# A change to a kernel

A Trainium2 kernel in raw Bass. Each change is traced through the code before it is run; then its result is given, and at the end why.

## The inputs

From the reference program:

~~~python
kernel_name = 'mk_conv_seq_d1_conv_nchw256_r2_f9725c'
_drawn_inputs = setup_inputs
def setup_inputs(seed: int=0):
    np.random.seed(seed)
    _w = jnp.asarray
    def _rec_inputs():
        import jax
        import jax.numpy as jnp
        _gk = jax.random.key(seed)
        x = -0.0002928 + 1 * jax.random.normal(jax.random.fold_in(_gk, 1), (4, 128, 32, 32), jnp.float32)
        return x
    x = _rec_inputs()
    def _L0_conv_setup():
        import jax, jax.numpy as jnp
        import numpy as np
        DIM = 128
        GROUPS = 32
        EPS = 1e-06
        key = jax.random.key(seed)
        ks = jax.random.split(key, 7)
        B, C, H, W = (4, DIM, 32, 32)
        s = 1.0 / np.sqrt(C)
        return {'x': jax.random.normal(ks[0], (B, C, H, W), dtype=jnp.float32), 'gamma': jnp.ones((C,), dtype=jnp.float32), 'beta': jnp.zeros((C,), dtype=jnp.float32), 'w_qkv': jax.random.normal(ks[1], (3 * C, C), dtype=jnp.float32) * s, 'b_qkv': jnp.zeros((3 * C,), dtype=jnp.float32), 'w_proj': jax.random.normal(ks[2], (C, C), dtype=jnp.float32) * s, 'b_proj': jnp.zeros((C,), dtype=jnp.float32)}
    _L0_conv_all = _L0_conv_setup()
    _L0_conv_in = {k: v for k, v in _L0_conv_all.items() if k in ('gamma', 'beta', 'w_qkv', 'b_qkv', 'w_proj', 'b_proj')}
    del _L0_conv_all
    return {'x': x, 'L0_conv_gamma': _L0_conv_in['gamma'], 'L0_conv_beta': _L0_conv_in['beta'], 'L0_conv_w_qkv': _L0_conv_in['w_qkv'], 'L0_conv_b_qkv': _L0_conv_in['b_qkv'], 'L0_conv_w_proj': _L0_conv_in['w_proj'], 'L0_conv_b_proj': _L0_conv_in['b_proj']}
def setup_inputs(seed=0):
    import zlib
    import numpy as np
    out = dict(_drawn_inputs(seed))
    spreads = {'L0_conv_gamma': (1.0, 0.2),
     'L0_conv_beta': (0.0, 0.1),
     'L0_conv_b_qkv': (0.0, 0.1),
     'L0_conv_b_proj': (0.0, 0.1)}
    factors = {}
    for name, (base, spread) in spreads.items():
        noise = np.random.default_rng([zlib.crc32(name.encode()), seed]).standard_normal(out[name].shape)
        drawn = base * np.exp(spread * noise) if base else spread * noise
        out[name] = jnp.asarray(drawn.astype(out[name].dtype))
    for name, factor in factors.items():
        out[name] = (out[name] * factor).astype(out[name].dtype)
    return out
~~~

## The kernel

This version passes the check below. Lines that stand in the diff are not repeated here, as marked.

~~~python
from contextlib import ExitStack
import math
import concourse.bass as bass
from concourse import mybir
ALU = mybir.AluOpType
ACT = mybir.ActivationFunctionType
# ... lines 7 to 13 stand in the diff
GROUP = 4
EPS = 1e-6
HALF = 512
TILES = N // P
CT = HALF // P
G = B * TILES
SLOTS = 2
RING = 4
PT_RING = 6
LAG = 4
Z_BOUND = math.sqrt(GROUP * N)
# ... lines 25 to 33 stand in the diff
    x_d = x.rearrange("b c h w -> b c (h w)")
    out_d = out.rearrange("b c h w -> b c (h w)")
    col = lambda v: v.rearrange("(c a) -> c a", a=1)
    with ExitStack() as ctx:
        def sb(name, shape, dt=F32):
            return ctx.enter_context(nc.sbuf_tensor(name, shape, dt))
        def pb(name, shape, dt=F32):
            return ctx.enter_context(nc.psum_tensor(name, shape, dt))
        def sem(name):
            return ctx.enter_context(nc.semaphore(name))
        x_sb = sb("x_sb", [P, B * N])
        wqkv_sb = sb("wqkv_sb", [P, 3, P])
        wp_sb = sb("wp_sb", [P, P])
        gamma_c = sb("gamma_c", [P, 1])
        gamma_row = sb("gamma_row", [P, P])
        beta_c = sb("beta_c", [P, 1])
        bq_c = sb("bq_c", [P, 1])
        bv_c = sb("bv_c", [P, 1])
# ... lines 52 to 57 stand in the diff
        group_sum = sb("group_sum", [P, P // GROUP])
        minus_half = sb("minus_half", [P, 1])
        wpT = sb("wpT", [P, P])
        a_raw = sb("a_raw", [P, P])
        w_raw = sb("w_raw", [P, P])
        a_mat = sb("a_mat", [P, P])
        w_mat = sb("w_mat", [P, P])
        c_raw = sb("c_raw", [P, 1])
        c_abs = sb("c_abs", [P, 1])
        ct = sb("ct", [P, 1])
        bo = sb("bo", [P, 1])
        a_rowmax = sb("a_rowmax", [P, 1])
        a_max = sb("a_max", [P, 4])
        w_max = sb("w_max", [P, 4])
        a_inv = sb("a_inv", [P, 1])
        w_inv = sb("w_inv", [P, 1])
        a_hi = sb("a_hi", [P, P], F16)
        a_lo = sb("a_lo", [P, P], F16)
        w_hi = sb("w_hi", [P, P], F16)
        w_lo = sb("w_lo", [P, P], F16)
        esc = sb("esc", [P, 1])
        neg_esc = sb("neg_esc", [P, 1])
        bn = sb("bn", [P, B, 2, 6])
        bn_seen = sb("bn_seen", [P, 2])
        chan_mv = sb("chan_mv", [P, B, 2])
        dev = sb("dev", [P, B])
        var_in = sb("var_in", [P, B])
        neg_mean = sb("neg_mean", [P, B])
        var_eps = sb("var_eps", [P, B])
        rstd = sb("rstd", [P, B])
        z32 = sb("z32", [P, N])
        z_hi = sb("z_hi", [P, B * N], F16)
        z_lo = sb("z_lo", [P, B * N], F16)
        t_hi = sb("t_hi", [P, B * N], F16)
        t_lo = sb("t_lo", [P, B * N], F16)
        v_hi = sb("v_hi", [P, B * N], F16)
        v_lo = sb("v_lo", [P, B * N], F16)
        row_max = sb("row_max", [P, G])
        exp_bias = sb("exp_bias", [P, G])
        row_sum = sb("row_sum", [P, G])
        rinv = sb("rinv", [P, G])
        probs = sb("probs", [P, RING, N])
        p_hl = sb("p_hl", [P, RING, 2, N], F16)
        ptT = sb("ptT", [P, PT_RING, 2, TILES, P], F16)
        oT_sb = sb("oT_sb", [P, 2, P])
        out_sb = sb("out_sb", [P, B * N])
        scores = pb("scores", [P, SLOTS, N])
# ... lines 105 to 113 stand in the diff
        consts = sem("consts")
        const_dve = sem("const_dve")
        const_warm = sem("const_warm")
        a_psum = sem("a_psum")
        c_psum = sem("c_psum")
        wpT_psum = sem("wpT_psum")
        w_psum = sem("w_psum")
        bo_psum = sem("bo_psum")
# ... lines 122 to 127 stand in the diff
        amax_all = sem("amax_all")
        amax_safe = sem("amax_safe")
        ainv_ready = sem("ainv_ready")
        ahi_ready = sem("ahi_ready")
        a_ready = sem("a_ready")
        wpT_ready = sem("wpT_ready")
        wraw_ready = sem("wraw_ready")
        wmat_ready = sem("wmat_ready")
        wmax_ready = sem("wmax_ready")
        wmax_all = sem("wmax_all")
        wmax_safe = sem("wmax_safe")
        winv_ready = sem("winv_ready")
        whi_ready = sem("whi_ready")
        w_ready = sem("w_ready")
        bn_done = sem("bn_done")
        chan_ready = sem("chan_ready")
        mean_psum = sem("mean_psum")
        dev_ready = sem("dev_ready")
        var_ready = sem("var_ready")
        var_psum = sem("var_psum")
        mean_ready = sem("mean_ready")
        vareps_ready = sem("vareps_ready")
        rstd_ready = sem("rstd_ready")
        z_ready = sem("z_ready")
        zhi_ready = sem("zhi_ready")
        zlo_ready = sem("zlo_ready")
        t_psum = sem("t_psum")
        thi_ready = sem("thi_ready")
        tlo_ready = sem("tlo_ready")
        v_psum = sem("v_psum")
        vhi_ready = sem("vhi_ready")
        vlo_ready = sem("vlo_ready")
        scores_ready = sem("scores_ready")
        max_ready = sem("max_ready")
        bias_ready = sem("bias_ready")
        exp_ready = sem("exp_ready")
        phi_ready = sem("phi_ready")
        plo_ready = sem("plo_ready")
        hi_transposed = [sem(f"hi_transposed{i}") for i in range(RING)]
        lo_transposed = [sem(f"lo_transposed{i}") for i in range(RING)]
        pv_ready = sem("pv_ready")
        rinv_ready = sem("rinv_ready")
        oT_ready = sem("oT_ready")
# ... lines 171 to 176 stand in the diff
        block = ctx.enter_context(nc.Block())
        @block.sync
        def _(sp):
# ... lines 180 to 188 stand in the diff
                sp.dma_start(out_d[b, :, s * P:(s + tiles) * P],
                             out_sb[:, first * P:(first + tiles) * P]).then_inc(stored, 16)
            for g in range(G):
                wait(sp, pv_ready, g - PT_RING + 1)
                sp.wait_ge(phi_ready, g + 1)
                sp.dma_start(ptT[:, g % PT_RING, 0], p_hl[:, g % RING, 0], transpose=True
                             ).then_inc(hi_transposed[g % RING], 16)
                sp.wait_ge(plo_ready, g + 1)
                sp.dma_start(ptT[:, g % PT_RING, 1], p_hl[:, g % RING, 1], transpose=True
                             ).then_inc(lo_transposed[g % RING], 16)
                done = g - LAG - CT
                if done >= 0 and done % CT == 0:
                    store(done, CT)
            for first in range(G - 2 * CT, G - CT, CT):
                store(first, CT)
            store(G - CT, CT - 1)
            store(G - 1, 1)
# ... lines 206 to 211 stand in the diff
                                    pattern=[[-1, P]], channel_multiplier=1).then_inc(consts, 1)
            pool.dma_start(beta_c[:], col(beta)).then_inc(c_loaded, 16)
            pool.dma_start(bq_c[:], col(b_qkv[0:P])).then_inc(c_loaded, 16)
            pool.dma_start(bv_c[:], col(b_qkv[2 * P:3 * P])).then_inc(o_loaded, 16)
            pool.dma_start(bp_c[:], col(b_proj)).then_inc(o_loaded, 16)
            def power(b):
                pool.wait_ge(vareps_ready, b + 1)
                nc.gpsimd.tensor_tensor(rstd[:, b:b + 1], var_eps[:, b:b + 1], minus_half[:], ALU.pow
                                        ).then_inc(rstd_ready, 1)
            def normalise(b, half):
                pool.wait_ge(rstd_ready, b + 1)
                pool.wait_ge(zlo_ready, b * 2)
                cols = slice(half * HALF, (half + 1) * HALF)
                nc.gpsimd.tensor_scalar(z32[:, cols], x_sb[:, b * N + half * HALF:b * N + (half + 1) * HALF],
                                        neg_mean[:, b:b + 1], rstd[:, b:b + 1], ALU.add, ALU.mult
                                        ).then_inc(z_ready, 1)
            def z_high(b, half):
                cols = slice(half * HALF, (half + 1) * HALF)
                pool.wait_ge(z_ready, b * 2 + half + 1)
                nc.gpsimd.tensor_copy(z_hi[:, b * N + half * HALF:b * N + (half + 1) * HALF], z32[:, cols]
                                      ).then_inc(zhi_ready, 1)
            def z_low(b, half):
                to = slice(b * N + half * HALF, b * N + (half + 1) * HALF)
                pool.wait_ge(zhi_ready, b * 2 + half + 1)
                nc.gpsimd.tensor_tensor(z_lo[:, to], z32[:, half * HALF:(half + 1) * HALF], z_hi[:, to],
                                        ALU.subtract).then_inc(zlo_ready, 1)
            def p_low(g):
                pool.wait_ge(phi_ready, g + 1)
                wait(pool, lo_transposed[g % RING], 16 * (g // RING))
                nc.gpsimd.tensor_tensor(p_hl[:, g % RING, 1], probs[:, g % RING], p_hl[:, g % RING, 0],
# ... lines 242 to 284 stand in the diff
                act.wait_ge(v_psum, b * 2 + half + 1)
# ... lines 286 to 291 stand in the diff
                                     scale=esc[:], accum_out=row_sum[:, g:g + 1]).then_inc(exp_ready, 1)
            def p_high(g):
# ... lines 294 to 310 stand in the diff
                if g == 0:
                    t_high(0, 1)
# ... lines 313 to 327 stand in the diff
                    dve.wait_ge(bn_done, b * 2 + 2)
                    nc.vector.tensor_copy(bn_seen[:], bn[:, b, :, 0])
# ... lines 330 to 356 stand in the diff
                cols = slice(b * N + half * HALF, b * N + (half + 1) * HALF)
                nc.vector.scalar_tensor_tensor(out=t_lo[:, cols], in0=misc[:, half], scalar=ct[:], in1=t_hi[:, cols],
                                               op0=ALU.add, op1=ALU.subtract).then_inc(tlo_ready, 1)
            def v_low(b, half):
                dve.wait_ge(vhi_ready, b * 2 + half + 1)
                cols = slice(b * N + half * HALF, b * N + (half + 1) * HALF)
                nc.vector.tensor_tensor(v_lo[:, cols], misc[:, half], v_hi[:, cols], ALU.subtract
                                        ).then_inc(vlo_ready, 1)
            def maxima(g):
                dve.wait_ge(scores_ready, g + 1)
                nc.vector.tensor_reduce(row_max[:, g:g + 1], scores[:, g % SLOTS], AX_X, ALU.max
                                        ).then_inc(max_ready, 1)
                dve.wait_ge(max_ready, g + 1)
                nc.vector.tensor_scalar(exp_bias[:, g:g + 1], row_max[:, g:g + 1], neg_esc[:],
                                        LOG2_P * math.log(2.0), ALU.mult, ALU.add).then_inc(bias_ready, 1)
            def inverse_sum(g):
                dve.wait_ge(exp_ready, g + 1)
                nc.vector.reciprocal(rinv[:, g:g + 1], row_sum[:, g:g + 1]).then_inc(rinv_ready, 1)
            def scale_output(g):
                dve.wait_ge(pv_ready, g + 1)
                dve.wait_ge(rinv_ready, g + 1)
                wait(dve, turned, g - 1)
                nc.vector.tensor_scalar(oT_sb[:, g % 2], o_ps[:, g % 2, 0:P], rinv[:, g:g + 1], w_max[:, 2:3],
                                        ALU.mult, ALU.mult).then_inc(oT_ready, 1)
            def add_input(g):
                dve.wait_ge(turned, g + 1)
                cols = slice(g * P, (g + 1) * P)
# ... lines 384 to 401 stand in the diff
            dve.wait_ge(cabs_ready, 1)
# ... lines 403 to 419 stand in the diff
                cols = slice(half * HALF, (half + 1) * HALF)
                nc.vector.tensor_tensor(z_lo[:, cols], z32[:, cols], z_hi[:, cols], ALU.subtract
# ... lines 422 to 461 stand in the diff
                if done >= 0:
                    scale_output(done)
                if g < G:
                    maxima(g)
                if done >= 0:
                    add_input(done)
# ... lines 468 to 494 stand in the diff
                cols = slice(b * N + half * HALF, b * N + (half + 1) * HALF)
                nc.tensor.matmul(misc[:, half], a_hi[:], z_hi[:, cols], start=True, stop=False)
                nc.tensor.matmul(misc[:, half], a_hi[:], z_lo[:, cols], start=False, stop=False)
                nc.tensor.matmul(misc[:, half], a_lo[:], z_hi[:, cols], start=False, stop=True).then_inc(t_psum, 1)
            def v_products(b, half):
                for k in range(CT):
                    first = b * N + (half * CT + k) * P
                    cols = slice(first, first + P)
                    dst = misc[:, half, k * P:(k + 1) * P]
                    nc.tensor.matmul(dst, z_hi[:, cols], w_hi[:], start=True, stop=False)
                    nc.tensor.matmul(dst, z_hi[:, cols], w_lo[:], start=False, stop=False)
                    last = nc.tensor.matmul(dst, z_lo[:, cols], w_hi[:], start=False, stop=True)
                last.then_inc(v_psum, 1)
            def score_tile(g):
                b, s = divmod(g, TILES)
                pe.wait_ge(tlo_ready, b * 2 + s // CT + 1)
                wait(pe, exp_ready, g - SLOTS + 1)
                if s == 0:
                    pe.wait_ge(zlo_ready, b * 2 + 2)
                rows = slice(g * P, (g + 1) * P)
                for half in range(2):
                    cols = slice(b * N + half * HALF, b * N + (half + 1) * HALF)
                    dst = scores[:, g % SLOTS, half * HALF:(half + 1) * HALF]
                    nc.tensor.matmul(dst, t_hi[:, rows], z_hi[:, cols], start=True, stop=False)
                    nc.tensor.matmul(dst, t_hi[:, rows], z_lo[:, cols], start=False, stop=False)
                    last = nc.tensor.matmul(dst, t_lo[:, rows], z_hi[:, cols], start=False, stop=True)
                last.then_inc(scores_ready, 1)
            def values(g):
                b = g // TILES
                pe.wait_ge(hi_transposed[g % RING], 16 * (g // RING + 1))
                wait(pe, out_ready, g - 1)
                pe.wait_ge(vlo_ready, b * 2 + 2)
                dst = o_ps[:, g % 2, 0:P]
                for k in range(TILES):
                    keys = slice(b * N + k * P, b * N + (k + 1) * P)
                    hi = ptT[:, g % PT_RING, 0, k]
                    nc.tensor.matmul(dst, hi, v_hi[:, keys], start=(k == 0), stop=False)
                    nc.tensor.matmul(dst, hi, v_lo[:, keys], start=False, stop=False)
                pe.wait_ge(lo_transposed[g % RING], 16 * (g // RING + 1))
                for k in range(TILES):
                    keys = slice(b * N + k * P, b * N + (k + 1) * P)
                    last = nc.tensor.matmul(dst, ptT[:, g % PT_RING, 1, k], v_hi[:, keys], start=False,
                                            stop=(k == TILES - 1))
                last.then_inc(pv_ready, 1)
# ... lines 539 to 609 stand in the diff
    import numpy as _np
    import concourse.bacc as _bacc
    from concourse import mybir as _mybir
    from concourse.bass_utils import run_bass_kernel_spmd as _run
    nc = _bacc.Bacc("TRN2", target_bir_lowering=False, num_devices=1)
    arrays, args = {}, []
    for name in _INS:
        a = _np.ascontiguousarray(inputs[name])
        arrays[f"in_{name}_dram"] = a
        args.append(nc.dram_tensor(f"in_{name}_dram", a.shape, _mybir.dt.from_np(a.dtype), kind="ExternalInput").ap())
    shape, dtype = _OUT
    out = nc.dram_tensor("out_0_dram", shape, _mybir.dt.from_np(_np.dtype(dtype)), kind="ExternalOutput").ap()
    attention_block(nc, *args, out)
    r = _run(nc, [arrays], core_ids=[0])
    return r.results[0]["out_0_dram"]
~~~

## The check

Each version is built for the chip and then run in the instruction-level simulator with its race detector on. The run must end, and the outputs must be finite and agree with the reference within bounds. A version can fail by a data race, a semaphore race, a deadlock, NaN or inf, wrong values, a read of memory that it has not written, or a refusal by the build. The simulator fills memory that was never written with NaN and refuses most reads of bytes that still belong to an earlier tile.

## Change 1, to the kernel above

~~~diff
--- before.py
+++ after.py
@@ -7,7 +7,6 @@
 F32 = mybir.dt.float32
 F16 = mybir.dt.float16
 AX_X = mybir.AxisListType.X
-RMAX = bass.bass_isa.ReduceOp.max
 P = 128
 B = 4
 N = 1024
@@ -25,9 +24,7 @@
 T_MAX = 2.0
 C_PER_A = P * Z_BOUND
 V_MAX = 4.0
-WARM_UP = 8
-WARM_GAP = 2
-W_LOADS = 3
+WARM_UP = 4
 TINY = 1e-30
 LOG2_P = 10
 def attention_block(nc, x, gamma, beta, w_qkv, b_qkv, w_proj, b_proj, out):
@@ -52,6 +49,9 @@
         bp_c = sb("bp_c", [P, 1])
         ident32 = sb("ident32", [P, P])
         ones16 = sb("ones16", [P, P], F16)
+        ones32 = sb("ones32", [P, P])
+        a_diag = sb("a_diag", [P, P])
+        w_diag = sb("w_diag", [P, P])
         warm = sb("warm", [P, HALF], F16)
         zero32 = sb("zero32", [P, P])
         group_avg = sb("group_avg", [P, P])
@@ -105,9 +105,11 @@
         o_ps = pb("o_ps", [P, 2, HALF])
         misc = pb("misc", [P, 2, HALF])
         x_first = [sem("x_first0"), sem("x_first1")]
-        x_rest = sem("x_rest")
-        wqkv_loaded = sem("wqkv_loaded")
-        w_loaded = sem("w_loaded")
+        x_rest = [sem(f"x_rest{b}") for b in range(1, B)]
+        wqk_loaded = sem("wqk_loaded")
+        wvp_loaded = sem("wvp_loaded")
+        gcol_loaded = sem("gcol_loaded")
+        grow_loaded = sem("grow_loaded")
         c_loaded = sem("c_loaded")
         o_loaded = sem("o_loaded")
         zeroed = sem("zeroed")
@@ -122,6 +124,10 @@
         araw_ready = sem("araw_ready")
         amat_ready = sem("amat_ready")
         amax_row = sem("amax_row")
+        adiag_ready = sem("adiag_ready")
+        wdiag_ready = sem("wdiag_ready")
+        amax_psum = sem("amax_psum")
+        wmax_psum = sem("wmax_psum")
         craw_ready = sem("craw_ready")
         cabs_ready = sem("cabs_ready")
         amax_ready = sem("amax_ready")
@@ -171,6 +177,9 @@
         turned = sem("turned")
         out_ready = sem("out_ready")
         stored = sem("stored")
+        def stat(b, which):
+            at = 2 * P + 2 * b + which
+            return o_ps[:, 0, at:at + 1]
         def wait(eng, s, value):
             if value > 0:
                 eng.wait_ge(s, value)
@@ -180,9 +189,11 @@
             for half in range(2):
                 cols = slice(half * HALF, (half + 1) * HALF)
                 sp.dma_start(x_sb[:, cols], x_d[0, :, cols]).then_inc(x_first[half], 16)
-            sp.wait_ge(w_loaded, 16 * W_LOADS)
+            sp.wait_ge(wqk_loaded, 16)
+            sp.wait_ge(gcol_loaded, 16)
+            sp.wait_ge(grow_loaded, 16)
             for b in range(1, B):
-                sp.dma_start(x_sb[:, b * N:(b + 1) * N], x_d[b]).then_inc(x_rest, 16)
+                sp.dma_start(x_sb[:, b * N:(b + 1) * N], x_d[b]).then_inc(x_rest[b - 1], 16)
             def store(first, tiles):
                 b, s = divmod(first, TILES)
                 sp.wait_ge(out_ready, first + tiles)
@@ -206,6 +217,7 @@
             sp.wait_ge(stored, 16 * (G // CT + 1))
         @block.gpsimd
         def _(pool):
+            pool.dma_start(gamma_c[:], col(gamma)).then_inc(gcol_loaded, 16)
             nc.gpsimd.memset(zero32[:], 0.0).then_inc(zeroed, 1)
             pool.wait_ge(zeroed, 1)
             nc.gpsimd.affine_select(out=ident32[:], in_=zero32[:], compare_op=ALU.not_equal, fill=1.0, base=0,
@@ -242,43 +254,41 @@
                                         ALU.subtract).then_inc(plo_ready, 1)
             pool.wait_ge(const_dve, 2)
             power(0)
-            pool.wait_ge(amax_ready, 1)
-            nc.gpsimd.partition_all_reduce(a_max[:, 1:2], a_max[:, 0:1], P, RMAX).then_inc(amax_all, 1)
-            power(1)
-            pool.wait_ge(wmax_ready, 1)
-            nc.gpsimd.partition_all_reduce(w_max[:, 1:2], w_max[:, 0:1], P, RMAX).then_inc(wmax_all, 1)
-            for half in range(2):
-                normalise(1, half)
-            for half in range(2):
-                z_high(1, half)
-            for half in range(2):
-                z_low(1, half)
             for g in range(G):
                 b, s = divmod(g, TILES)
                 p_low(g)
-                if b + 2 < B:
-                    if s == 4:
-                        power(b + 2)
-                    if s in (5, 6):
-                        normalise(b + 2, s - 5)
-                    if s == 7:
-                        z_high(b + 2, 0)
+                if g == 1:
+                    power(1)
+                    normalise(1, 0)
+                    normalise(1, 1)
+                if g in (3, 4):
+                    z_low(1, g - 3)
+                if s == 7 and b + 2 < B:
+                    power(b + 2)
+                    normalise(b + 2, 0)
                 if b >= 1 and b + 1 < B:
                     if s == 0:
-                        z_high(b + 1, 1)
-                    if s in (1, 2):
-                        z_low(b + 1, s - 1)
+                        normalise(b + 1, 1)
+                    if s in (1, 3):
+                        z_high(b + 1, s // 2)
+                    if s in (2, 4):
+                        z_low(b + 1, s // 2 - 1)
         @block.scalar
         def _(act):
-            act.dma_start(wqkv_sb[:], w_qkv.rearrange("(t o) c -> o t c", t=3)).then_inc(wqkv_loaded, 16)
-            act.dma_start(wp_sb[:], w_proj).then_inc(w_loaded, 16)
+            w_d = w_qkv.rearrange("(t o) c -> o t c", t=3)
+            act.dma_start(wqkv_sb[:, 0:2], w_d[:, 0:2]).then_inc(wqk_loaded, 16)
             act.dma_start(gamma_row[:], gamma.rearrange("(a c) -> a c", a=1).broadcast_to([P, P])
-                          ).then_inc(w_loaded, 16)
-            act.dma_start(gamma_c[:], col(gamma)).then_inc(w_loaded, 16)
+                          ).then_inc(grow_loaded, 16)
+            act.dma_start(wqkv_sb[:, 2], w_d[:, 2]).then_inc(wvp_loaded, 16)
+            act.dma_start(wp_sb[:], w_proj).then_inc(wvp_loaded, 16)
+            def z_high(b, half):
+                act.wait_ge(z_ready, b * 2 + half + 1)
+                nc.scalar.activation(z_hi[:, b * N + half * HALF:b * N + (half + 1) * HALF],
+                                     z32[:, half * HALF:(half + 1) * HALF], ACT.Copy).then_inc(zhi_ready, 1)
             def t_high(b, half):
                 act.wait_ge(t_psum, b * 2 + half + 1)
                 if b == 0 and half == 0:
-                    act.wait_ge(a_ready, 5)
+                    act.wait_ge(a_ready, 2)
                 nc.scalar.activation(t_hi[:, b * N + half * HALF:b * N + (half + 1) * HALF], misc[:, half],
                                      ACT.Identity, bias=ct[:]).then_inc(thi_ready, 1)
             def v_high(b, half):
@@ -286,6 +296,8 @@
                 nc.scalar.activation(v_hi[:, b * N + half * HALF:b * N + (half + 1) * HALF], misc[:, half],
                                      ACT.Copy).then_inc(vhi_ready, 1)
             def exponentials(g):
+                if g == 0:
+                    act.wait_ge(a_ready, 4)
                 act.wait_ge(bias_ready, g + 1)
                 wait(act, plo_ready, g - RING + 1)
                 nc.scalar.activation(probs[:, g % RING], scores[:, g % SLOTS], ACT.Exp, bias=exp_bias[:, g:g + 1],
@@ -294,17 +306,15 @@
                 act.wait_ge(exp_ready, g + 1)
                 wait(act, hi_transposed[g % RING], 16 * (g // RING))
                 nc.scalar.activation(p_hl[:, g % RING, 0], probs[:, g % RING], ACT.Copy).then_inc(phi_ready, 1)
-            act.wait_ge(amat_ready, 1)
+            act.wait_ge(a_psum, 1)
             nc.scalar.activation(a_raw[:], scores[:, 0, 0:P], ACT.Copy).then_inc(araw_ready, 1)
             act.wait_ge(wpT_psum, 1)
             nc.scalar.activation(wpT[:], scores[:, 1, 0:P], ACT.Copy).then_inc(wpT_ready, 1)
-            for half in range(2):
-                act.wait_ge(z_ready, half + 1)
-                nc.scalar.activation(z_hi[:, half * HALF:(half + 1) * HALF], z32[:, half * HALF:(half + 1) * HALF],
-                                     ACT.Copy).then_inc(zhi_ready, 1)
+            z_high(0, 0)
+            z_high(0, 1)
+            act.wait_ge(w_psum, 1)
+            nc.scalar.activation(w_raw[:], scores[:, 1, HALF:HALF + P], ACT.Copy).then_inc(wraw_ready, 1)
             t_high(0, 0)
-            act.wait_ge(wmat_ready, 1)
-            nc.scalar.activation(w_raw[:], scores[:, 1, HALF:HALF + P], ACT.Copy).then_inc(wraw_ready, 1)
             for g in range(G):
                 b, s = divmod(g, TILES)
                 exponentials(g)
@@ -313,15 +323,17 @@
                 p_high(g)
                 if s in (1, 2):
                     v_high(b, s - 1)
-                if s in (5, 6) and b + 1 < B:
-                    t_high(b + 1, s - 5)
+                if g in (3, 4):
+                    z_high(1, g - 3)
+                if s in (6, 7) and b + 1 < B:
+                    t_high(b + 1, s - 6)
         @block.vector
         def _(dve):
             def channel_stats(b, half):
                 if b == 0:
                     dve.wait_ge(x_first[half], 16)
                 else:
-                    dve.wait_ge(x_rest, 16 * (B - 1))
+                    dve.wait_ge(x_rest[b - 1], 16)
                 nc.vector.bn_stats(bn[:, b, half, :], x_sb[:, b * N + half * HALF:b * N + (half + 1) * HALF]
                                    ).then_inc(bn_done, 1)
                 if half == 1:
@@ -330,27 +342,28 @@
                     nc.vector.bn_aggr(chan_mv[:, b], bn[:, b].rearrange("p a f -> p (a f)")).then_inc(chan_ready, 1)
             nc.vector.memset(minus_half[:], -0.5).then_inc(const_dve, 1)
             nc.vector.memset(ones16[:], 1.0).then_inc(const_dve, 1)
+            nc.vector.memset(ones32[:], 1.0).then_inc(const_dve, 1)
             nc.vector.memset(warm[:], 0.0).then_inc(const_warm, 1)
             dve.wait_ge(consts, 1)
             nc.vector.tensor_reduce(group_sum[:], ident32[:].rearrange("p (g j) -> p g j", j=GROUP),
                                     AX_X, ALU.add).then_inc(const_dve, 1)
-            dve.wait_ge(const_dve, 3)
+            dve.wait_ge(const_dve, 4)
             nc.vector.tensor_scalar(group_avg[:].rearrange("p (g j) -> p g j", j=GROUP),
                                     group_sum[:].unsqueeze(2).broadcast_to([P, P // GROUP, GROUP]),
                                     1.0 / GROUP, None, ALU.mult).then_inc(const_dve, 1)
             def group_mean(b):
                 dve.wait_ge(mean_psum, b + 1)
                 dve.wait_ge(chan_ready, b + 1)
-                nc.vector.tensor_scalar(dev[:, b:b + 1], chan_mv[:, b, 0:1], misc[:, 0, 0:1], None, ALU.subtract
+                nc.vector.tensor_scalar(dev[:, b:b + 1], chan_mv[:, b, 0:1], stat(b, 0), None, ALU.subtract
                                         ).then_inc(dev_ready, 1)
-                nc.vector.tensor_scalar(neg_mean[:, b:b + 1], misc[:, 0, 0:1], -1.0, None, ALU.mult
+                nc.vector.tensor_scalar(neg_mean[:, b:b + 1], stat(b, 0), -1.0, None, ALU.mult
                                         ).then_inc(mean_ready, 1)
                 dve.wait_ge(dev_ready, b + 1)
                 nc.vector.tensor_scalar(var_in[:, b:b + 1], dev[:, b:b + 1], dev[:, b:b + 1], chan_mv[:, b, 1:2],
                                         ALU.mult, ALU.add).then_inc(var_ready, 1)
             def group_var(b):
                 dve.wait_ge(var_psum, b + 1)
-                nc.vector.tensor_scalar(var_eps[:, b:b + 1], misc[:, 1, 0:1], EPS, None, ALU.add
+                nc.vector.tensor_scalar(var_eps[:, b:b + 1], stat(b, 1), EPS, None, ALU.add
                                         ).then_inc(vareps_ready, 1)
             def t_low(b, half):
                 dve.wait_ge(thi_ready, b * 2 + half + 1)
@@ -384,18 +397,19 @@
                 nc.vector.scalar_tensor_tensor(out=out_sb[:, cols], in0=o_ps[:, g % 2, P:2 * P], scalar=bo[:],
                                                in1=x_sb[:, cols], op0=ALU.add, op1=ALU.add).then_inc(out_ready, 1)
             channel_stats(0, 0)
-            channel_stats(0, 1)
-            dve.wait_ge(w_loaded, 16 * W_LOADS)
+            dve.wait_ge(gcol_loaded, 16)
+            dve.wait_ge(grow_loaded, 16)
             dve.wait_ge(a_psum, 1)
             nc.vector.scalar_tensor_tensor(out=a_mat[:], in0=scores[:, 0, 0:P], scalar=gamma_c[:],
                                            in1=gamma_row[:], op0=ALU.mult, op1=ALU.mult).then_inc(amat_ready, 1)
+            channel_stats(0, 1)
             dve.wait_ge(amat_ready, 1)
             nc.vector.tensor_reduce(a_rowmax[:], a_mat[:], AX_X, ALU.max, apply_absolute_value=True
                                     ).then_inc(amax_row, 1)
-            group_mean(0)
             dve.wait_ge(c_psum, 1)
             nc.vector.tensor_scalar(c_raw[:], scores[:, 0, HALF:HALF + 1], gamma_c[:], None, ALU.mult
                                     ).then_inc(craw_ready, 1)
+            group_mean(0)
             dve.wait_ge(craw_ready, 1)
             nc.vector.tensor_reduce(c_abs[:], c_raw[:], AX_X, ALU.max, apply_absolute_value=True
                                     ).then_inc(cabs_ready, 1)
@@ -403,17 +417,28 @@
             dve.wait_ge(amax_row, 1)
             nc.vector.scalar_tensor_tensor(out=a_max[:, 0:1], in0=c_abs[:], scalar=1.0 / C_PER_A, in1=a_rowmax[:],
                                            op0=ALU.mult, op1=ALU.max).then_inc(amax_ready, 1)
+            dve.wait_ge(amax_ready, 1)
+            nc.vector.tensor_scalar(a_diag[:], ident32[:], a_max[:, 0:1], None, ALU.mult).then_inc(adiag_ready, 1)
             group_var(0)
+            dve.wait_ge(amax_psum, 1)
+            nc.vector.tensor_reduce(a_max[:, 1:2], o_ps[:, 1, 0:P], AX_X, ALU.max).then_inc(amax_all, 1)
             dve.wait_ge(rstd_ready, 1)
             dve.wait_ge(mean_ready, 1)
             for half in range(2):
                 cols = slice(half * HALF, (half + 1) * HALF)
                 nc.vector.tensor_scalar(z32[:, cols], x_sb[:, cols], neg_mean[:, 0:1], rstd[:, 0:1],
                                         ALU.add, ALU.mult).then_inc(z_ready, 1)
-            channel_stats(1, 0)
-            channel_stats(1, 1)
-            group_mean(1)
-            group_var(1)
+            dve.wait_ge(amax_all, 1)
+            nc.vector.tensor_scalar(a_max[:, 2:3], a_max[:, 1:2], 1.0 / T_MAX, TINY, ALU.mult, ALU.max
+                                    ).then_inc(amax_safe, 1)
+            dve.wait_ge(amax_safe, 1)
+            nc.vector.reciprocal(a_inv[:], a_max[:, 2:3]).then_inc(ainv_ready, 1)
+            dve.wait_ge(ainv_ready, 1)
+            nc.vector.tensor_scalar(a_hi[:], a_mat[:], a_inv[:], None, ALU.mult).then_inc(ahi_ready, 1)
+            nc.vector.tensor_scalar(ct[:], c_raw[:], a_inv[:], None, ALU.mult).then_inc(a_ready, 1)
+            dve.wait_ge(ahi_ready, 1)
+            nc.vector.scalar_tensor_tensor(out=a_lo[:], in0=a_mat[:], scalar=a_inv[:], in1=a_hi[:],
+                                           op0=ALU.mult, op1=ALU.subtract).then_inc(a_ready, 1)
             def z_low_first(half):
                 dve.wait_ge(z_ready, half + 1)
                 dve.wait_ge(zhi_ready, half + 1)
@@ -422,40 +447,35 @@
                                         ).then_inc(zlo_ready, 1)
             z_low_first(0)
             z_low_first(1)
-            dve.wait_ge(amax_all, 1)
-            nc.vector.tensor_scalar(a_max[:, 2:3], a_max[:, 1:2], 1.0 / T_MAX, TINY, ALU.mult, ALU.max
-                                    ).then_inc(amax_safe, 1)
-            dve.wait_ge(amax_safe, 1)
-            nc.vector.reciprocal(a_inv[:], a_max[:, 2:3]).then_inc(ainv_ready, 1)
             nc.vector.tensor_scalar(esc[:], a_max[:, 2:3], 1.0 / math.sqrt(P), None, ALU.mult).then_inc(a_ready, 1)
             nc.vector.tensor_scalar(neg_esc[:], a_max[:, 2:3], -1.0 / math.sqrt(P), None, ALU.mult
                                     ).then_inc(a_ready, 1)
-            dve.wait_ge(ainv_ready, 1)
-            nc.vector.tensor_scalar(a_hi[:], a_mat[:], a_inv[:], None, ALU.mult).then_inc(ahi_ready, 1)
-            nc.vector.tensor_scalar(ct[:], c_raw[:], a_inv[:], None, ALU.mult).then_inc(a_ready, 1)
-            dve.wait_ge(ahi_ready, 1)
-            nc.vector.scalar_tensor_tensor(out=a_lo[:], in0=a_mat[:], scalar=a_inv[:], in1=a_hi[:],
-                                           op0=ALU.mult, op1=ALU.subtract).then_inc(a_ready, 2)
             dve.wait_ge(w_psum, 1)
             nc.vector.tensor_scalar(w_mat[:], scores[:, 1, HALF:HALF + P], gamma_c[:], None, ALU.mult
                                     ).then_inc(wmat_ready, 1)
             dve.wait_ge(wmat_ready, 1)
             nc.vector.tensor_reduce(w_max[:, 0:1], w_mat[:], AX_X, ALU.max, apply_absolute_value=True
                                     ).then_inc(wmax_ready, 1)
+            dve.wait_ge(wmax_ready, 1)
+            nc.vector.tensor_scalar(w_diag[:], ident32[:], w_max[:, 0:1], None, ALU.mult).then_inc(wdiag_ready, 1)
             t_low(0, 0)
+            channel_stats(1, 0)
+            dve.wait_ge(wmax_psum, 1)
+            nc.vector.tensor_reduce(w_max[:, 1:2], o_ps[:, 1, P:2 * P], AX_X, ALU.max).then_inc(wmax_all, 1)
             dve.wait_ge(wmax_all, 1)
             nc.vector.tensor_scalar(w_max[:, 2:3], w_max[:, 1:2], 1.0 / V_MAX, TINY, ALU.mult, ALU.max
                                     ).then_inc(wmax_safe, 1)
             dve.wait_ge(wmax_safe, 1)
             nc.vector.reciprocal(w_inv[:], w_max[:, 2:3]).then_inc(winv_ready, 1)
-            dve.wait_ge(winv_ready, 1)
-            nc.vector.tensor_scalar(w_hi[:], w_mat[:], w_inv[:], None, ALU.mult).then_inc(whi_ready, 1)
-            dve.wait_ge(whi_ready, 1)
-            nc.vector.scalar_tensor_tensor(out=w_lo[:], in0=w_mat[:], scalar=w_inv[:], in1=w_hi[:],
-                                           op0=ALU.mult, op1=ALU.subtract).then_inc(w_ready, 1)
-            dve.wait_ge(bo_psum, 1)
-            dve.wait_ge(o_loaded, 32)
-            nc.vector.tensor_tensor(bo[:], bp_c[:], o_ps[:, 0, 0:1], ALU.add).then_inc(w_ready, 1)
+            def w_halves():
+                dve.wait_ge(winv_ready, 1)
+                nc.vector.tensor_scalar(w_hi[:], w_mat[:], w_inv[:], None, ALU.mult).then_inc(whi_ready, 1)
+                dve.wait_ge(whi_ready, 1)
+                nc.vector.scalar_tensor_tensor(out=w_lo[:], in0=w_mat[:], scalar=w_inv[:], in1=w_hi[:],
+                                               op0=ALU.mult, op1=ALU.subtract).then_inc(w_ready, 1)
+                dve.wait_ge(bo_psum, 1)
+                dve.wait_ge(o_loaded, 32)
+                nc.vector.tensor_tensor(bo[:], bp_c[:], o_ps[:, 0, 0:1], ALU.add).then_inc(w_ready, 1)
             for g in range(G + LAG + 1):
                 b, s = divmod(g, TILES)
                 done = g - LAG - 1
@@ -468,27 +488,35 @@
                 if 1 <= g <= G:
                     inverse_sum(g - 1)
                 if g == 0:
+                    w_halves()
                     t_low(0, 1)
+                    channel_stats(1, 1)
+                if g == 1:
+                    group_mean(1)
+                if g == 2:
+                    group_var(1)
                 if s in (2, 3) and b < B:
                     v_low(b, s - 2)
-                if s in (6, 7) and b + 1 < B:
-                    t_low(b + 1, s - 6)
                 if b + 2 < B:
-                    if s in (0, 1):
-                        channel_stats(b + 2, s)
-                    if s == 3:
+                    if s in (4, 5):
+                        channel_stats(b + 2, s - 4)
+                    if s == 6:
                         group_mean(b + 2)
-                    if s == 4:
+                    if s == 7:
                         group_var(b + 2)
+                if s == 7 and b + 1 < B:
+                    t_low(b + 1, 0)
+                if s == 0 and 1 <= b < B:
+                    t_low(b, 1)
         @block.tensor
         def _(pe):
             def group_mean(b):
                 pe.wait_ge(chan_ready, b + 1)
-                nc.tensor.matmul(misc[:, 0, 0:1], group_avg[:], chan_mv[:, b, 0:1], start=True, stop=True
+                nc.tensor.matmul(stat(b, 0), group_avg[:], chan_mv[:, b, 0:1], start=True, stop=True
                                  ).then_inc(mean_psum, 1)
             def group_var(b):
                 pe.wait_ge(var_ready, b + 1)
-                nc.tensor.matmul(misc[:, 1, 0:1], group_avg[:], var_in[:, b:b + 1], start=True, stop=True
+                nc.tensor.matmul(stat(b, 1), group_avg[:], var_in[:, b:b + 1], start=True, stop=True
                                  ).then_inc(var_psum, 1)
             def t_products(b, half):
                 pe.wait_ge(zlo_ready, b * 2 + half + 1)
@@ -539,71 +567,64 @@
             def turn(g):
                 pe.wait_ge(oT_ready, g + 1)
                 nc.tensor.transpose(o_ps[:, g % 2, P:2 * P], oT_sb[:, g % 2], ident32[:]).then_inc(turned, 1)
-            pe.wait_ge(wqkv_loaded, 16)
+            pe.wait_ge(wqk_loaded, 16)
             nc.tensor.matmul(scores[:, 0, 0:P], wqkv_sb[:, 0], wqkv_sb[:, 1], start=True, stop=True
                              ).then_inc(a_psum, 1)
-            pe.wait_ge(consts, 1)
-            pe.wait_ge(w_loaded, 16 * W_LOADS)
-            nc.tensor.transpose(scores[:, 1, 0:P], wp_sb[:], ident32[:]).then_inc(wpT_psum, 1)
-            pe.wait_ge(const_dve, 4)
-            group_mean(0)
             pe.wait_ge(araw_ready, 1)
             pe.wait_ge(c_loaded, 32)
             nc.tensor.matmul(scores[:, 0, HALF:HALF + 1], a_raw[:], beta_c[:], start=True, stop=False)
             nc.tensor.matmul(scores[:, 0, HALF:HALF + 1], wqkv_sb[:, 1], bq_c[:], start=False, stop=True
                              ).then_inc(c_psum, 1)
+            pe.wait_ge(const_dve, 5)
+            group_mean(0)
+            pe.wait_ge(consts, 1)
+            pe.wait_ge(wvp_loaded, 32)
+            nc.tensor.transpose(scores[:, 1, 0:P], wp_sb[:], ident32[:]).then_inc(wpT_psum, 1)
             group_var(0)
+            pe.wait_ge(adiag_ready, 1)
+            nc.tensor.matmul(o_ps[:, 1, 0:P], ones32[:], a_diag[:], start=True, stop=True).then_inc(amax_psum, 1)
             pe.wait_ge(wpT_ready, 1)
             nc.tensor.matmul(scores[:, 1, HALF:HALF + P], wqkv_sb[:, 2], wpT[:], start=True, stop=True
                              ).then_inc(w_psum, 1)
             pe.wait_ge(const_warm, 1)
             for _ in range(WARM_UP):
                 nc.tensor.matmul(scores[:, 1, 0:HALF], ones16[:], warm[:], start=True, stop=True)
-            pe.wait_ge(vareps_ready, 1)
-            pe.wait_ge(mean_ready, 1)
-            group_mean(1)
-            group_var(1)
-            pe.wait_ge(a_ready, 5)
-            pe.wait_ge(mean_ready, 2)
+            pe.wait_ge(a_ready, 2)
             t_products(0, 0)
+            pe.wait_ge(wdiag_ready, 1)
+            nc.tensor.matmul(o_ps[:, 1, P:2 * P], ones32[:], w_diag[:], start=True, stop=True).then_inc(wmax_psum, 1)
             pe.wait_ge(wraw_ready, 1)
             pe.wait_ge(o_loaded, 32)
             nc.tensor.matmul(o_ps[:, 0, 0:1], w_raw[:], beta_c[:], start=True, stop=False)
             nc.tensor.matmul(o_ps[:, 0, 0:1], wpT[:], bv_c[:], start=False, stop=True).then_inc(bo_psum, 1)
-            for _ in range(WARM_GAP):
-                nc.tensor.matmul(scores[:, 1, 0:HALF], ones16[:], warm[:], start=True, stop=True)
-            pe.wait_ge(wmat_ready, 1)
+            t_products(0, 1)
             for g in range(G + LAG + 1):
                 b, s = divmod(g, TILES)
                 if g < G:
+                    if g == 1:
+                        pe.wait_ge(wmat_ready, 1)
                     score_tile(g)
                 if g > LAG:
                     turn(g - LAG - 1)
                 if LAG <= g < G + LAG:
                     values(g - LAG)
-                if g == 0:
-                    pe.wait_ge(vareps_ready, 2)
-                    t_products(0, 1)
+                if g == 1:
+                    group_mean(1)
+                if g == 2:
+                    group_var(1)
                 if b < B:
                     if s in (1, 2):
                         if g < TILES:
                             pe.wait_ge(w_ready, 2)
                         pe.wait_ge(tlo_ready, b * 2 + s)
                         v_products(b, s - 1)
-                    if s == 3 and b + 2 < B:
-                        pe.wait_ge(vlo_ready, b * 2 + 1)
+                    if s == 6 and b + 2 < B:
                         group_mean(b + 2)
-                    if s == 4 and b + 2 < B:
-                        pe.wait_ge(vlo_ready, b * 2 + 2)
+                    if s == 7 and b + 2 < B:
                         group_var(b + 2)
-                    if s == 5 and b + 1 < B:
-                        pe.wait_ge(mean_ready, min(b + 3, B))
-                        pe.wait_ge(vlo_ready, b * 2 + 1)
-                        t_products(b + 1, 0)
-                    if s == 6 and b + 1 < B:
-                        pe.wait_ge(vareps_ready, min(b + 3, B))
-                        pe.wait_ge(vlo_ready, b * 2 + 2)
-                        t_products(b + 1, 1)
+                    if s in (6, 7) and b + 1 < B:
+                        pe.wait_ge(vlo_ready, b * 2 + s - 5)
+                        t_products(b + 1, s - 6)
 _INS = ['x', 'L0_conv_gamma', 'L0_conv_beta', 'L0_conv_w_qkv', 'L0_conv_b_qkv', 'L0_conv_w_proj', 'L0_conv_b_proj']
 _OUT = ((4, 128, 32, 32), 'float32')
 def kernel(**inputs):
~~~

### Trace

1. The hunks, in order.
- Constants: `RMAX`, `WARM_GAP`, `W_LOADS` go; `WARM_UP` becomes 4.
- New SBUF tensors `ones32`, `a_diag`, `w_diag`.
- Load semaphores are split: `x_rest[0..2]`, `wqk_loaded`, `wvp_loaded`, `gcol_loaded`, `grow_loaded`.
- New `adiag_ready`, `wdiag_ready`, `amax_psum`, `wmax_psum`.
- `stat(b, which)` is column 256+2b+which of `o_ps[:, 0]`.
- SP and Pool: new load waits; `gamma_c` load moves to Pool.
- Pool loop: `partition_all_reduce` goes; batch work is rescheduled.
- ACT: loads split; `a_raw` waits on `a_psum`, `w_raw` on `w_psum`; `z_high(1, ·)` moves here; `t_high` at s = 6, 7.
- DVE: `const_dve` gains one increment; statistics read `stat`; maxima come through PE; `a_ready` totals 4.
- PE: prologue reordered; statistics write `stat`; two `ones32` matmuls write `o_ps[:, 1]`.

2. PSUM banks. A bank holds 512 fp32 per partition. `scores` [P, 2, 1024] is four banks: S0a, S0b, S1a, S1b. `o_ps` [P, 2, 512] is O0 and O1, `misc` is M0 and M1. All accesses below span 128 partitions, so they share every quadrant. The Trainium skill, page "PSUM — Partial Sum Buffer", states that two engines on one bank and quadrant at once collide, read against read included and at disjoint columns too, and that PSUM is to be guarded by bank.

3. Semaphore counts. `const_dve` increments: `minus_half`, `ones16`, `ones32`, `group_sum`, `group_avg`, so 5; DVE waits for 4 before `group_avg`, PE for 5. `a_ready`: `ct` 1, `a_lo` 2, `esc` 3, `neg_esc` 4, all from DVE, whose queue is strict FIFO; PE and `t_high` wait for 2, `exponentials(0)` for 4. `wvp_loaded` has two DMAs and is waited at the full 32. Each `x_rest[b-1]`, `wqk_loaded`, `gcol_loaded`, `grow_loaded` has one DMA and is waited at 16. The counts agree.

4. Bank S0a: who reads it after `a_psum`? ACT now runs `act.wait_ge(a_psum, 1)` and copies `scores[:, 0, 0:P]` to `a_raw`. DVE runs `dve.wait_ge(a_psum, 1)` and reads `in0=scores[:, 0, 0:P]` for `a_mat`. The removed line `act.wait_ge(amat_ready, 1)` put ACT behind DVE's read. Does another line order them? DVE's waits before `a_mat` are `consts`, `const_dve`, `x_first[0]`, `gcol_loaded`, `grow_loaded`, `a_psum`. None follows from ACT's copy: the DMAs are issued earlier and complete independently. ACT has no wait before the copy except `a_psum`. `araw_ready` is waited only by PE, and DVE depends on that path first at `c_psum`, after `a_mat`. Both reads are released by one increment and touch S0a with nothing between them. This is an ACT-read against DVE-read bank conflict, unordered on every schedule.

5. Bank S1b: the same pattern? The old `act.wait_ge(wmat_ready, 1)` is replaced by `act.wait_ge(w_psum, 1)` before `w_raw` reads `scores[:, 1, HALF:HALF + P]`. DVE reads the same bytes for `w_mat` after `dve.wait_ge(w_psum, 1)`. DVE's last ACT-derived wait is `zhi_ready` 2 in `z_low_first(1)`, raised by `z_high(0, 1)`, the ACT instruction just before `w_raw`. So ACT's `w_raw` read runs beside DVE's `z_low_first(1)`, `esc`, `neg_esc`, `w_mat`. `wraw_ready` reaches only PE. A second unordered pair of reads on one bank.

6. Bank O0 in the loop: `stat` beside `values` and `turn`. For b = 1, `stat` is columns 258 and 259.
- PE, g = 1: `group_mean(1)` waits for `chan_ready` 2, raised in `channel_stats(1, 1)` after `w_halves`, which read `o_ps[:, 0, 0:1]`. Closed.
- PE, g = 2: `group_var(1)` waits for `var_ready` 2, after both DVE reads of `stat(1, 0)`. Closed.
- PE, g = 4: `values(0)` writes `o_ps[:, 0, 0:P]` after `vlo_ready` 2, from DVE `v_low(0, 1)` at g = 3, behind `group_var(1)` at g = 2. Closed.
- PE, g = 6: `values(2)` writes O0, raises `pv_ready` 3, then `group_mean(2)` writes column 260. DVE at g = 6 must run its `group_mean(2)`, waiting on `mean_psum` 3, before `scale_output(2)` at g = 7. That read comes later than the write.
- PE, g = 7: `turn(2)` writes O0 after `oT_ready` 3, raises `turned` 3; `values(3)` goes to O1; `group_var(2)` writes column 261 of O0 after `var_ready` 3, which DVE raised at g = 6. DVE at g = 7 runs `add_input(2)` on `turned` 3 and reads `o_ps[:, 0, P:2 * P]`. The PE waits between are `hi_transposed`, `lo_transposed`, `vlo_ready` 2 and `out_ready` 2 in `values(3)`; `out_ready` 2 is `add_input(1)`. `out_ready` 3 is not waited. A PE write and a DVE read of O0 are unordered.
- g = 15 repeats it: `turn(10)` and `add_input(10)` on O0, `group_var(3)` at column 263.

7. Do the `start=True` statistics matmuls break an accumulation in O0? Each `values` group is issued whole, and matmuls complete in program order. `group_mean` and `group_var` fall between groups, so clearing the bits leaves finished data alone.

8. Bank O1 in the prologue. The `a_diag` matmul follows `adiag_ready`; DVE reduces after `amax_psum`. The `w_diag` matmul waits for `wdiag_ready`, raised after that reduce. Each output row holds every partition's maximum, so the free-axis max equals the old all-reduce. `ones32` is covered by `const_dve` 5. Closed.

9. Deadlock, batch 1. Pool at g = 1 needs `vareps_ready` 2 from DVE g = 2, which needs PE `group_var(1)` at g = 2; PE needs `score_tile(2)` with `exp_ready` 1 only. ACT `z_high(1, 0)` at g = 3 waits on `z_ready` 3; `exponentials` up to g = 3 have no `plo_ready` wait. Pool `z_low(1, 0)` follows `p_low(3)`, and `exponentials(4)` needs `plo_ready` 1. `score_tile(8)` needs `tlo_ready` 3 from DVE g = 7, via `t_high(1, 0)` at ACT g = 6. For batch 3, `normalise(3, 0)` at g = 15 waits for `zlo_ready` 6, reached at g = 12. No cycle appears.

10. `misc` reuse. `v_products(1, 1)` at g = 10 waits for `tlo_ready` 4, DVE `t_low(1, 1)` at g = 8. `t_products(b + 1, s - 6)` waits for `vlo_ready` b·2+1 and b·2+2, the last readers of M0 and M1. `score_tile(0)` overwrites S0 after `tlo_ready` 1, and `score_tile(1)` overwrites S1 after `wmat_ready` and `wraw_ready`. These close.

11. Weighing. Counts, values and liveness hold. Three unordered PSUM bank pairs remain. The earliest is step 4, ACT and DVE reading S0a on `a_psum`, then step 5. Both are read against read; the printed lines do not show how the detector treats that. Step 6 is a write against a read on O0 at g = 7 and does not depend on it. All three lack an ordering on every schedule, so the run is expected to fail with a PSUM bank conflict.

Verdict before the run: it fails with a data race (chance of passing: 7 in 100).

### Result

The version failed with a data race.

~~~text
PsumBankConflict: PSUM bank conflict (core 0): DVE READ(scores) and the earlier Activation READ(scores) both use PSUM bank 0, partitions 0-31, and nothing orders them: the earlier instruction is Activation instruction #5 and engine DVE is only synchronized with Activation instructions through #0.
Prior Instruction I-391 : ACT Activation wait:S[a_psum]>=1 out=[dt.float32@a_raw_set:[[128, 128], [1, 128]]] in=[dt.float32@scores_set:[[2048, 128], [1, 128]], 0, 1, 0] func=ActivationFunctionType.Copy  update:S[araw_ready]++1
Current Instruction I-637 : DVE TensorScalarPtr wait:S[a_psum]>=1 out=[dt.float32@a_mat_set:[[128, 128], [1, 128]]] in=[dt.float32@scores_set:[[2048, 128], [1, 128]], dt.float32@gamma_c_set:[[1, 128], [1, 1]], dt.float32@gamma_row_set:[[128, 128], [1, 128]]] op0=AluOpType.mult reverse0=False op1=AluOpType.mult reverse1=False apply_transpose=False is_tensor_scalar_addr=False is_scalar_tensor_tensor=True is_tensor_tensor_scan=False negate_second_output=False  update:S[amat_ready]++1
~~~

## Trying a fix

Step 4 found this fault: ACT `I-391` fills `a_raw` and DVE `I-637` fills `a_mat`, both reading bank 0 of `scores` on `a_psum` alone. Steps 5 and 6 name two like gaps. Each reader or writer needs a wait on the other side's completed read: `amat_ready`, `wmat_ready` and, before `group_var(b + 2)`, `out_ready`.

~~~diff
--- before.py
+++ after.py
@@ -307,5 +307,5 @@
                 wait(act, hi_transposed[g % RING], 16 * (g // RING))
                 nc.scalar.activation(p_hl[:, g % RING, 0], probs[:, g % RING], ACT.Copy).then_inc(phi_ready, 1)
-            act.wait_ge(a_psum, 1)
+            act.wait_ge(amat_ready, 1)
             nc.scalar.activation(a_raw[:], scores[:, 0, 0:P], ACT.Copy).then_inc(araw_ready, 1)
             act.wait_ge(wpT_psum, 1)
@@ -313,5 +313,5 @@
             z_high(0, 0)
             z_high(0, 1)
-            act.wait_ge(w_psum, 1)
+            act.wait_ge(wmat_ready, 1)
             nc.scalar.activation(w_raw[:], scores[:, 1, HALF:HALF + P], ACT.Copy).then_inc(wraw_ready, 1)
             t_high(0, 0)
@@ -622,4 +622,5 @@
                         group_mean(b + 2)
                     if s == 7 and b + 2 < B:
+                        pe.wait_ge(out_ready, g - LAG)
                         group_var(b + 2)
                     if s in (6, 7) and b + 1 < B:
~~~

The ACT copies now follow DVE's reads of the same banks. At g = 7 and 15 PE waits for `out_ready` 3 and 11, raised by `add_input(2)` and `add_input(10)`, whose inputs PE has already issued, so no cycle appears. DVE's `a_mat` and `w_mat` need nothing that ACT raises after these waits. The remaining risk is another bank pair or a shared semaphore in the rescheduled loop that the first fault hid. Chance of passing: 84 in 100.

The patched version passed the check.

The patched version passed, so the run bears out the three added orders together; no run tested the `wmat_ready` or `out_ready` hunk alone, and it was not run on a chip. The patch cures the reported fault. It gives up ACT's early copy into `a_raw`, which now also waits for `channel_stats(0, 0)` and the gamma loads. The S0a and S1b pairs could instead be mended on DVE, with `araw_ready` and `wraw_ready`.

## Why change 1 failed

The rule comes from the Trainium skill, page "PSUM — Partial Sum Buffer": two engines must not access one bank and quadrant at once, even when both only read. Before the change, `act.wait_ge(amat_ready, 1)` held ACT's copy behind DVE's read.

A chip is exposed as well whenever the two reads overlap in time: the page reports a `PSUM_COLLISION` error and mostly wrong data for colliding readers, ScalarE read against VectorE read included. This kernel on a chip: not run.

The trace in hindsight. Step 4 decided it. The message settles step 11's doubt, since reads against reads are reported.

One false phrase: step 9, "`score_tile(2)` with `exp_ready` 1 only"; it also waits for `tlo_ready` 0·2 + 2//4 + 1 = 1. The liveness finding is unaffected.

The further faults of steps 5 and 6 never showed in a message of their own. The patched version orders both: `wmat_ready` for step 5's pair, and `out_ready` 3 and 11 before `group_var(2)` and `group_var(3)` for step 6's.

To carry over. When a change points a PSUM reader's wait straight at the matmul's semaphore, check whether another engine may access the same bank and quadrant with nothing that orders the two. The replaced wait may have been what ordered the two readers, and read against read needs an order too.
